# A change to a kernel

A Trainium2 kernel in raw Bass. Each change is traced through the code before it is run; then its result is given, and at the end why.

## The inputs

From the reference program:

~~~python
kernel_name = 'mk_early_fusion_d2_tok_img256_r4_d71518'
~~~

The reference program's inputs, by name, type and shape:

~~~text
x: float32 [16, 3, 128, 128]
txt: float32 [16, 128, 64]
L0_tok_W: float32 [64, 768]
L0_tok_b: float32 [64]
L0_attn_Wq: float32 [512, 64]
L0_attn_Wk: float32 [64, 64]
L0_attn_Wv: float32 [64, 64]
L0_attn_Wo: float32 [64, 512]
L0_ffn_Wg: float32 [64, 8]
L0_ffn_bg: float32 [8]
L0_ffn_W1: float32 [8, 64, 128]
L0_ffn_b1: float32 [8, 128]
L0_ffn_W2: float32 [8, 128, 64]
L0_ffn_b2: float32 [8, 64]
L1_attn_slow_W: float32 [1296, 64]
L1_attn_out_W: float32 [64, 256]
L1_attn_ln_g: float32 [64]
L1_attn_ln_b: float32 [64]
L1_ffn_attention_mask: float32 [8, 1, 1, 1024]
L1_ffn_wr: float32 [64, 1]
L1_ffn_br: float32 [1]
L1_ffn_w1: float32 [64, 256]
L1_ffn_b1: float32 [256]
L1_ffn_w2: float32 [256, 64]
L1_ffn_b2: float32 [64]
~~~

## The kernel

This version passes the check below. Parts that the changes do not touch are left out, as marked.

~~~python
import concourse.bass as bass
from concourse import mybir
from contextlib import ExitStack
F32 = mybir.dt.float32
F32R = mybir.dt.float32r
ALU = mybir.AluOpType
ACT = mybir.ActivationFunctionType
AXL = mybir.AxisListType
IMAGES, CHANNELS, SIDE, PATCH = 16, 3, 128, 16
GRID = SIDE // PATCH
D = 64
SEQ = GRID * GRID + 128
P = 128
TILES = IMAGES * SEQ // P
HEADS = 8
PAIRS = HEADS // 2
EXPERTS, HIDDEN = 8, 128
# ... lines 18 to 21 left out
FFN_HIDDEN = 256
KEPT = SEQ // 2 - 1
EPS = 1e-5
def token_mixer_kernel(nc, x, txt, tok_W, tok_b, Wq, Wk, Wv, Wo, Wg, bg, W1, b1, W2, b2, slow_W, out_W,
                       ln_g, ln_b, wr, br, w1, fb1, w2, fb2, out):
    ctx = ExitStack()
    with ctx:
        ps = ctx.enter_context(nc.psum_tensor("ps", [P, 8, 512], F32))
# ... lines 30 to 37 left out
        xn = sb("xn", [P, TILES, 2, D])
        ident = sb("ident", [P, P])
        stat = sb("stat", [P, 2, TILES])
        slowT = sb("slowT", [D, HEADS, 162])
        WoutT = sb("WoutT", [P, 2, D])
        b1T = sb("b1T", [P, EXPERTS])
        fb1T = sb("fb1T", [P, 2])
        bg_sb = sb("bg_sb", [P, EXPERTS])
        tokb_sb = sb("tokb_sb", [P, D])
# ... lines 47 to 50 left out
        fb2_sb = sb("fb2_sb", [P, D])
        FW1, FWR, FWG = 0, FFN_HIDDEN, FFN_HIDDEN + P
        fsplit = sb("fsplit", [P, FFN_HIDDEN + P + EXPERTS], F32R)
# ... lines 54 to 56 left out
        Nh = early("Nh", [P, HEADS, P], F32R)
        WvT = early("WvT", [P, P], F32R)
        W1s = early("W1s", [P, EXPERTS, HIDDEN], F32R)
        W1_raw = early("W1_raw", [P, EXPERTS, HIDDEN])
        fraw = early("fraw", [P, FFN_HIDDEN + P + EXPERTS])
# ... lines 62 to 71 left out
        slowA = early("slowA", [96, HEADS, D])
        slowB = early("slowB", [66, HEADS, D])
        outW_raw = early("outW_raw", [D, 256])
        b1_raw = early("b1_raw", [EXPERTS, HIDDEN])
        fb1_raw = early("fb1_raw", [2, P])
        embed = Place()
        tokW_raw = embed("tokW_raw", [D, CHANNELS * PATCH * PATCH])
        tokWT = embed("tokWT", [CHANNELS * PATCH, PATCH, D])
        pixels = embed("pixels", [CHANNELS * PATCH, IMAGES * GRID * SIDE])
        embed.stack.close()
        attn = Place()
        cen = attn("cen", [P, TILES, D])[:, :, :]
        sq = attn("sq", [P, TILES, D])[:, :, :]
# ... lines 85 to 117 left out
        xT = fast("xT", [D, TILES * P])
# ... lines 119 to 128 left out
        hsT = fast("hsT", [P, 2, SEQ])
        fast.stack.close()
        late = Place()
        xTH3 = late("xTH3", [P, TILES * P], F32R)
        xTL3 = late("xTL3", [P, TILES * P], F32R)
        cen3 = late("cen3", [P, TILES, D])[:, :, :]
        sq3 = late("sq3", [P, TILES, D])[:, :, :]
# ... lines 136 to 145 stand in the diff
        late.stack.close()
        def sem(name):
            return ctx.enter_context(nc.semaphore(name))
        ld_attn, ld_slow, ld_tok, ld_image, ld_text, ld_rep, ld_moe, ld_ffn, ld_bias = (
            sem(n) for n in ("ld_attn", "ld_slow", "ld_tok", "ld_image", "ld_text", "ld_rep", "ld_moe", "ld_ffn", "ld_bias"))
        ld_image = [sem(f"ld_image{c}") for c in range(4)]
        ident_set, masks_set, b2_set = sem("ident_set"), sem("masks_set"), sem("b2_set")
        wr_set, split_high, split_low = sem("wr_set"), sem("split_high"), sem("split_low")
        tokw_ready, tokw_evac, embed_ready = sem("tokw_ready"), sem("tokw_evac"), sem("embed_ready")
        wt_ready, wt_evac, wt2_ready, wt2_evac = sem("wt_ready"), sem("wt_evac"), sem("wt2_ready"), sem("wt2_evac")
        vec = sem("vec")
        var_ready, std_ready = sem("var_ready"), sem("std_ready")
        norm_ready = sem("norm_ready")
        tr_ready, tr_evac_a, tr_evac_v = sem("tr_ready"), sem("tr_evac_a"), sem("tr_evac_v")
        qp_ready, qp_evac, score_ready, max_ready, exp_done, wos_ready, g_ready, g_evac, mix_ready, mix_used = (
            sem(n) for n in ("qp_ready", "qp_evac", "score_ready", "max_ready", "exp_done", "wos_ready", "g_ready",
                             "g_evac", "mix_ready", "mix_used"))
        gt_ready, gt_evac = sem("gt_ready"), sem("gt_evac")
        rinv_set, q_high, v_ready, v_evac = (sem(n) for n in ("rinv_set", "q_high", "v_ready", "v_evac"))
        gate_ready, mask_ready, maskT_ready, maskT_evac, bias_ready, bias_used = (
            sem(n) for n in ("gate_ready", "mask_ready", "maskT_ready", "maskT_evac", "bias_ready", "bias_used"))
        zero_set, pick_set, emask_ready, emask_evac = (sem(n) for n in ("zero_set", "pick_set", "emask_ready", "emask_evac"))
        up_ready, gelu_done, spread_ready, masked, down_done, yT_evac, y_ready, y_used = (
            sem(n) for n in ("up_ready", "gelu_done", "spread_ready", "masked", "down_done", "yT_evac", "y_ready", "y_used"))
        proj_ready, raw_ready, rk_in, rk_exp, pre_used, hs_ready, soft_in, soft_exp, hsT_ready, hsT_evac, mixo_ready, mixo_used = (
            sem(n) for n in ("proj_ready", "raw_ready", "rk_in", "rk_exp", "pre_used", "hs_ready", "soft_in",
                             "soft_exp", "hsT_ready", "hsT_evac", "mixo_ready", "mixo_used"))
        coef_prod, coef_used, query_ready, beta_ready, values_ready, ksum_ready = (
# ... lines 174 to 183 stand in the diff
        def in_range(s):
            return not isinstance(s, int) or 0 <= s < IMAGES
        def attention_loop(eng, step):
            for s in range(4):
                step(s, s % 2, s // 2)
            with eng.Fori(2, IMAGES // 2 - 1) as q:
                for e in range(2):
# ... lines 191 to 193 left out
        class Steps:
            def __init__(self, eng, s):
                self.eng, self.s, self.base, self.n = eng, s, 0, 0
            def then(self, ins):
                ins.then_inc(self.s, 1)
                self.n += 1
                self.eng.wait_ge(self.s, self.base + self.n)
        SLOW_BANKS = (0, 1, 4)
        EMASK_BANKS = (5, 6, 7, 0, 5, 6)
        SCALE = float(D // HEADS) ** -0.5
        def chunk(n):
            return (2 * (n // 3) - n % 3) % 3
        def columns(n, half):
            hd, r = 2 * (n // 3) + half, (n % 3 + half) % 3
            return (8 * r + hd - chunk(n)) // 3
        FEATURES = 5 * DH + 2
# ... lines 210 to 212 left out
        HALF_ROW = ROW // 2
        U_BANK, HS_BANK, OUT_BANK = 4, 6, 7
# ... lines 215 to 229 left out
        def query_parts(to, i):
            source = ps[:, i % 2, 0:2 * SEQ].rearrange("p (h r u) -> p h r u", h=2, r=3)
# ... lines 232 to 234 left out
        def f32(a):
            return a.bitcast(F32)
        block = ctx.enter_context(nc.Block())
        @block.sync
        def _(sp):
            sp.dma_start(tokW_raw[:, :], tok_W).then_inc(ld_tok, 16)
            pix_v = pixels[:, :].rearrange("p (n i w) -> p n i w", n=IMAGES, i=GRID)
            for n in range(IMAGES):
                for k in range(CHANNELS):
                    sp.dma_start(pix_v[PATCH * k:PATCH * k + PATCH, n, :, :], x[n, k, :, :].rearrange("(i y) w -> y i w", y=PATCH))\
                      .then_inc(ld_image[n // 4], 16)
            for half in range(2):
                rows_ = slice(D * half, D * half + D)
                sp.dma_start(W1_raw[rows_, :, :], W1.rearrange("e d k -> d e k")).then_inc(ld_moe, 16)
                sp.dma_start(fraw[rows_, FWG:FWG + EXPERTS], Wg).then_inc(ld_moe, 16)
                sp.dma_start(wr_raw[rows_, :], wr).then_inc(ld_moe, 16)
                sp.dma_start(fraw[rows_, FW1:FW1 + FFN_HIDDEN], w1).then_inc(ld_moe, 16)
# ... lines 252 to 261 stand in the diff
            pool.wait_ge(ident_set, 1)
            pool.affine_select(out=ident[:, :], in_=ident[:, :], compare_op=ALU.not_equal, fill=1.0, base=0,
                               pattern=[[-1, P]], channel_multiplier=1).then_inc(ident_set, 1)
            for c in range(8):
                pool.dma_start(b2rep[8 * c:8 * c + 8, :], b2).then_inc(ld_rep, 16)
            for dst, src in ((bg_sb, bg), (tokb_sb, tok_b), (g_sb, ln_g), (b_sb, ln_b), (br_sb, br), (fb2_sb, fb2)):
                pool.dma_start(dst[:, :], src.partition_broadcast(P)).then_inc(ld_bias, 16)
            pool.wait_ge(ld_rep, 8 * 16)
            pool.tensor_copy(b2blk[:, :, :], b2rep[:, :].unsqueeze(1).to_broadcast([D, 8, D])).then_inc(b2_set, 1)
            pool.wait_ge(b2_set, 1)
            pool.affine_select(out=b2blk[:, :, :], in_=b2blk[:, :, :], compare_op=ALU.is_ge, fill=0.0, base=0,
                               pattern=[[-8, 8], [0, D]], channel_multiplier=1).then_inc(b2_set, 1)
            pool.wait_ge(b2_set, 2)
            pool.affine_select(out=b2blk[:, :, :], in_=b2blk[:, :, :], compare_op=ALU.is_ge, fill=0.0, base=7,
# ... lines 276 to 278 left out
            def by_unit(a, n):
                return a.unsqueeze(1).to_broadcast([P, n, a.shape[1]])
            def values_and_keys(t):
                pool.wait_ge(beta_ready, t + 1)
                ut = UU[:, t, :].rearrange("p (r d) -> p r d", d=DH)
                pool.tensor_tensor(ut, ut, beta[t % 2][:, :, :].rearrange("p u c -> p (u c)").unsqueeze(2)
                                   .to_broadcast([P, BOTH, DH]), ALU.mult).then_inc(values_ready, 1)
# ... lines 286 to 294 left out
            def coef_products(t, c):
# ... lines 296 to 298 left out
                for i in range(n):
                    to = COEF1_ROWS[m % 2][:, i, :].rearrange("p (u d) -> p u d", d=DH)
                    ins = pool.tensor_tensor(to, KK[:, 4 * c + i, :].rearrange("p (u c d) -> p c u d", c=2, d=DH)[:, 0, :, :],
                                             QE1[t % 2][:, :, :], ALU.mult)
# ... lines 303 to 314 left out
                if t + 1 < IMAGES:
                    for c in range(min(2, coef_chunks(t + 2))):
                        coef_products(t + 1, c)
            pool.wait_ge(norm_ready, 4)
            masks = Steps(pool, masks_set)
            masks.then(pool.memset(earlier[:, :, :], 1.0))
            for rows_, k, base in ((slice(0, P), 0, 0), (slice(0, D), 1, P), (slice(D, P), 1, 0), (slice(0, P), 2, D)):
# ... lines 322 to 327 stand in the diff
                act.dma_start(Wq_raw[:, :, half, :], Wq.rearrange("(h k) c -> k h c", k=D)).then_inc(ld_attn, 16)
                act.dma_start(Wv_raw[:, half, :], Wv).then_inc(ld_attn, 16)
            act.dma_start(Wk_raw[:, :], Wk).then_inc(ld_attn, 16)
            act.dma_start(Wo_raw[:, :], Wo).then_inc(ld_attn, 16)
            act.dma_start(slowA[0:64, :, :], slow_W.rearrange("(h f) c -> f h c", h=HEADS)[0:64, :, :]).then_inc(ld_slow, 16)
            act.dma_start(slowA[64:96, :, :], slow_W.rearrange("(h f) c -> f h c", h=HEADS)[96:128, :, :]).then_inc(ld_slow, 16)
            act.dma_start(slowB[0:32, :, :], slow_W.rearrange("(h f) c -> f h c", h=HEADS)[64:96, :, :]).then_inc(ld_slow, 16)
            act.dma_start(slowB[32:66, :, :], slow_W.rearrange("(h f) c -> f h c", h=HEADS)[128:162, :, :]).then_inc(ld_slow, 16)
            act.dma_start(outW_raw[:, :], out_W).then_inc(ld_slow, 16)
            act.dma_start(b1_raw[:, :], b1).then_inc(ld_slow, 16)
            act.dma_start(fb1_raw[:, :], fb1.rearrange("(a k) -> a k", a=2)).then_inc(ld_slow, 16)
            hv = h[:, :, :].rearrange("p (q r) d -> p q r d", r=3)
            tv = txt.rearrange("(q two) s d -> two s q d", two=2)
# ... lines 341 to 349 stand in the diff
            act.wait_ge(wt_ready, 2)
            act.activation(WvT[:, :], ps[:, 7, 256:384], ACT.Copy).then_inc(split_high, 1)
            act.activation(WoT[:, 0:8, :], ps[:, 6, :], ACT.Copy).then_inc(wt_evac, 1)
            act.activation(WoT[:, 8:12, :], ps[:, 7, 0:256], ACT.Copy).then_inc(wt_evac, 1)
            act.activation(WoutT[:, :, :], ps[:, 7, 384:512], ACT.Copy).then_inc(wt_evac, 1)
            act.wait_ge(ld_moe, 10 * 16)
            act.activation(W1s[:, :, :], W1_raw[:, :, :], ACT.Copy).then_inc(split_high, 1)
            act.wait_ge(wr_set, 1)
            act.activation(fsplit[:, :], fraw[:, :], ACT.Copy).then_inc(split_high, 1)
            act.wait_ge(wt2_ready, 1)
            act.activation(b1T[:, :], ps[:, 5, 0:8], ACT.Copy).then_inc(wt2_evac, 1)
            act.activation(fb1T[:, :], ps[:, 5, 8:10], ACT.Copy).then_inc(wt2_evac, 1)
            for c in range(3):
                n = min(3, HEADS - 3 * c)
                act.activation(slowT[:, 3 * c:3 * c + n, :], ps[0:D, SLOW_BANKS[c], 0:162 * n], ACT.Copy).then_inc(wt2_evac, 1)
            def std(k):
                act.wait_ge(var_ready, k + 1)
                act.activation(stat[:, 1, :], stat[:, 1, :], ACT.Sqrt).then_inc(std_ready, 1)
            def split_xT(k, high):
                for c in range(6):
                    act.wait_ge(tr_ready, 6 * k + c + 1)
                    act.activation(high[:, 512 * c:512 * c + 512], ps[:, c, :], ACT.Copy).then_inc(tr_evac_a, 1)
            std(0)
            split_xT(0, xTH)
            def q_halves(b, e):
                wait(act, score_ready, b * 6 - 6)
                for i in range(PAIRS):
                    act.wait_ge(qp_ready, b * 4 + (i + 1))
                    for to, source in query_parts(Qs[e], i):
                        act.activation(to, source, ACT.Copy).then_inc(q_high, 1)
            def exps(b, e):
                wait(act, gt_ready, b - 1)
                wait(act, wos_ready, b - 1)
                for m in range(6):
                    act.wait_ge(max_ready, b * 6 + m + 1)
                    for s in range(2):
                        n = 2 * m + s
                        act.activation(probs[e][:, n, :], ps[:, 2 + m % 3, SEQ * s:SEQ * s + SEQ], ACT.Exp,
                                       bias=negmax[e][:, n:n + 1], accum_out=rowsum[e][:, n:n + 1]).then_inc(exp_done, 1)
            def evacuate_gt(b):
                act.wait_ge(gt_ready, b + 1)
                wait(act, g_ready, b)
                act.activation(GT01[:, :], ps[:, 6, 0:SEQ], ACT.Copy).then_inc(gt_evac, 1)
                act.activation(GT2[:, :], ps[0:D, 6, SEQ:2 * SEQ], ACT.Copy).then_inc(gt_evac, 1)
            def evacuate_g(b, e):
                act.wait_ge(g_ready, b + 1)
                wait(act, mix_ready, b - 1)
                act.activation(Glo[e][:, :, :], ps[:, 5, SEQ:2 * SEQ], ACT.Copy).then_inc(g_evac, 1)
                act.activation(Ghi[e][:, :, :], ps[0:D, 7, SEQ:2 * SEQ], ACT.Copy).then_inc(g_evac, 1)
            def attention_step(s, e, q):
                if in_range(s - 2):
                    evacuate_g(s - 2, e)
                if in_range(s + 1):
                    q_halves(s + 1, 1 - e)
                if in_range(s):
                    exps(s, e)
                if in_range(s - 1):
                    evacuate_gt(s - 1)
            q_halves(0, 0)
            attention_loop(act, attention_step)
            std(1)
            split_xT(1, xTH)
            act.wait_ge(maskT_ready, 3)
            for c in range(3):
                act.activation(maskT[:, c, :], ps[0:D, 1, P * c:P * c + P], ACT.Copy).then_inc(maskT_evac, 1)
            act.activation(pick[:, :, :], ident[:, 0:EXPERTS].unsqueeze(2).to_broadcast([P, EXPERTS, P]), ACT.Copy)\
               .then_inc(pick_set, 1)
            act.wait_ge(zero_set, 1)
            for c in range(6):
                act.wait_ge(emask_ready, c + 1)
                act.activation(expert_mask[0:EXPERTS, 512 * c:512 * c + 512], ps[0:EXPERTS, EMASK_BANKS[c], :], ACT.Copy)\
                   .then_inc(emask_evac, 1)
            def gelus(ch, before):
                for e in range(EXPERTS):
                    act.wait_ge(up_ready, ch * 8 + (e + 1))
                    act.wait_ge(down_done, ch * 8 + (e + 1))
                    act.activation(hid[e % 4], ps[:, e % 2, :], ACT.Gelu, bias=b1T[:, e:e + 1]).then_inc(gelu_done, 1)
                    if e == 1 and before:
                        summed_rows(ch - 1)
            def summed_rows(ch):
                act.wait_ge(down_done, ch * 8 + 12)
                act.wait_ge(y_ready, ch + 1)
                act.activation(yT[:, :], ps[0:D, 4, :], ACT.Copy).then_inc(yT_evac, 1)
# ... lines 433 to 467 left out
            for t in range(IMAGES):
# ... lines 469 to 473 left out
                if t:
                    act.wait_ge(u_sum, t)
                    act.activation(UU[:, t, :].rearrange("p (b r) -> p b r", b=2), ps[:, U_BANK:U_BANK + 2, 0:HALF_ROW],
                                   ACT.Copy).then_inc(u_evac, 1)
# ... lines 478 to 482 left out
                act.activation(hs[t % 2][:, :, :], ps[:, HS_BANK, 0:HALF_ROW].rearrange("p (u d) -> p u d", d=DH), ACT.Copy)\
# ... lines 484 to 486 left out
            split_xT(3, xTH3)
            with act.Fori(0, 3) as c2:
                for e in range(2):
                    ch = c2 * 2 + e
                    for a in range(2):
                        act.wait_ge(fup_ready, ch * 2 + a + 1)
# ... lines 493 to 498 stand in the diff
                return pe.matmul(o, lhsT, rhs, start=start, stop=stop)
            def tr(o, in_):
                k = in_.shape[0]
                return pe.transpose(o, in_, ident[0:k, 0:k])
            def mm_split(o, lhsT, high, low):
                mm(o, lhsT, high, stop=False)
                return mm(o, lhsT, low, start=False)
            pe.wait_ge(ident_set, 2)
            pe.wait_ge(ld_tok, 16)
# ... lines 508 to 513 stand in the diff
                          Wk_raw[:, :].unsqueeze(1).to_broadcast([D, 2, D]))
            last.then_inc(wt_ready, 1)
            for n in range(12):
                for half in range(2):
                    k = columns(n, half)
                    mm(ps[D * half:D * half + D, 6 + n // 8, D * (n % 8):D * (n % 8) + D], Wo_raw[:, k:k + 505:8], ident[0:D, 0:D])
            mm(ps[:, 7, 256:384], Wv_raw[:, :, :], ident[0:D, 0:D].unsqueeze(1).to_broadcast([D, 2, D]))
            pe.wait_ge(ld_slow, 7 * 16)
# ... lines 522 to 537 stand in the diff
            for hd in range(HEADS):
                c0 = 162 * (hd % 3)
                tr(ps[0:D, SLOW_BANKS[hd // 3], c0:c0 + 96], slowA[:, hd, :])
                last = tr(ps[0:D, SLOW_BANKS[hd // 3], c0 + 96:c0 + 162], slowB[:, hd, :])
            last.then_inc(wt2_ready, 1)
            pe.wait_ge(wt_evac, 3)
            pe.wait_ge(wt2_evac, 5)
            def transpose_x(k, src, rows_):
                pe.wait_ge(norm_ready, k + 1)
                for t in range(TILES):
                    last = tr(ps[0:rows_, t // 4, P * (t % 4):P * (t % 4) + P], src[:, t])
                    if t % 4 == 3:
                        last.then_inc(tr_ready, 1)
            transpose_x(0, xn, P)
            pe.wait_ge(tr_evac_v, 6)
            def queries(b, e):
                high, low = (x_[:, bass.ds(b * SEQ, SEQ)].rearrange("c (u r) -> c r u", r=3) for x_ in (xTH, xTL))
                for i in range(PAIRS):
                    wait(pe, qp_evac, b * 12 + (3 * i - 3))
                    for k in range(2):
                        last = mm_split(ps[:, i % 2, SEQ * k:SEQ * k + SEQ], Nh[:, 2 * i + k, :], high, low)
                    last.then_inc(qp_ready, 1)
            def scores(b, e, m):
                high, low = (x_[:, bass.ds(b * SEQ, SEQ)].rearrange("c (o j) -> c j o", j=3) for x_ in (xTH, xTL))
                pe.wait_ge(qp_evac, b * 12 + (3 * ((2 * m + 1) // 3) + 3))
                wait(pe, exp_done, b * 12 + (2 * m - 4))
                for s in range(2):
                    last = mm_split(ps[:, 2 + m % 3, SEQ * s:SEQ * s + SEQ], Qs[e][:, 2 * m + s, :, :], high, low)
                last.then_inc(score_ready, 1)
            def values(b):
                wait(pe, g_evac, b * 2)
                mm_split(ps[:, 5, 0:SEQ], WvT[:, :], xTH[:, bass.ds(b * SEQ, SEQ)], xTL[:, bass.ds(b * SEQ, SEQ)]).then_inc(v_ready, 1)
            def weigh(b, e, m):
# ... lines 571 to 573 left out
                for j, i in (divmod(2 * m, PAIRS), divmod(2 * m + 1, PAIRS)):
                    o = ps[D:P, 6, 0:SEQ] if j == 1 else ps[0:D, 6, SEQ * (j // 2):SEQ * (j // 2) + SEQ]
                    n = 3 * i + (2 * i - j) % 3
                    last = mm(o, WoS[e][:, n, :], probs[e][:, n, :], start=(i == 0), stop=(i == PAIRS - 1))
                if m == 5:
                    last.then_inc(gt_ready, 1)
            def turn(b):
# ... lines 581 to 584 left out
                mm(ps[:, 5, SEQ + P:2 * SEQ], GT2[:, 0:P], ident[0:D, 0:D])
                mm(ps[0:D, 7, SEQ:SEQ + P], GT01[:, P:SEQ], ident[:, :])
                mm(ps[0:D, 7, SEQ + P:2 * SEQ], GT2[:, P:SEQ], ident[0:D, 0:D]).then_inc(g_ready, 1)
            def mix(b, e):
                pe.wait_ge(g_evac, b * 2 + 2)
                mm(ps[:, 7, 0:SEQ], Vlo[e][:, :, :], Glo[e][:, :, :], stop=False)
                mm(ps[:, 7, 0:SEQ], Vhi[e][:, :, :], Ghi[e][:, :, :], start=False).then_inc(mix_ready, 1)
            def attention_step(s, e, q):
# ... lines 593 to 597 left out
                    mix(s - 2, e)
                if in_range(s - 1):
                    values(s - 1)
                for m in range(6):
                    if in_range(s):
                        scores(s, e, m)
                    if in_range(s - 1):
                        weigh(s - 1, 1 - e, m)
            queries(0, 0)
            attention_loop(pe, attention_step)
            transpose_x(1, xn, P)
            pe.wait_ge(tr_evac_v, 12)
            pe.wait_ge(split_low, 5)
            for t in range(TILES):
                o, wg = ps[:, 0, 8 * t:8 * t + 8], fsplit[:, FWG:FWG + EXPERTS]
                mm(o, xTH[:, P * t:P * t + P], wg, stop=False)
                last = mm(o, xTL[:, P * t:P * t + P], wg, start=False)
            last.then_inc(gate_ready, 1)
            pe.wait_ge(mask_ready, 1)
            for c in range(3):
                tr(ps[0:D, 1, P * c:P * c + P], mask[:, 8 * c:8 * c + 8, :]).then_inc(maskT_ready, 1)
            pe.wait_ge(b2_set, 3)
            for c in range(3):
                pe.wait_ge(maskT_evac, c + 1)
                mm(ps[:, 2 + c, :], maskT[:, c, :], b2blk[:, :, :]).then_inc(bias_ready, 1)
            pe.wait_ge(bias_used, 3)
            for c in range(6):
                if c >= 4:
                    pe.wait_ge(emask_evac, c - 3)
                for i in range(4):
                    last = tr(ps[0:EXPERTS, EMASK_BANKS[c], P * i:P * i + P], mask[:, 4 * c + i, :])
                last.then_inc(emask_ready, 1)
# ... lines 630 to 640 left out
            def rows(ch):
                pe.wait_ge(yT_evac, ch + 2)
                pe.wait_ge(y_used, ch + 1)
                for i in range(4):
                    last = mm(ps[:, 5, D * i:D * i + D], yT[:, P * i:P * i + P], ident[0:D, 0:D])
# ... lines 646 to 672 left out
            def project(t):
                wait(pe, raw_ready, 10 * t)
                here, there = xT[:, SEQ * t:SEQ * t + P], xT[:, SEQ * t + P:SEQ * t + SEQ]
                for b in range(2):
                    last = mm(ps[:, b, 0:3 * FEATURES], here, slowT[:, 3 * b:3 * b + 3, :])
# ... lines 678 to 680 left out
                for half in range(2):
                    rows_, hd = slice(D * half, D * half + D), 4 * half
                    mm(ps[rows_, 0, 2 * FEATURES:3 * FEATURES], there, slowT[:, hd, :])
                    last = mm(ps[rows_, 1, 0:3 * FEATURES], there, slowT[:, hd + 1:hd + 4, :])
                last.then_inc(proj_ready, 1)
            def sum_update(t):
                wait(pe, u_evac, t - 1)
                for c in range(sum_chunks(t)):
                    m = sums_before(t, False) + c
                    pe.wait_ge(prod_ready, m + 1)
                    for i in range(min(2, t - 2 * c)):
                        for half in range(2):
                            last = mm(ps[:, U_BANK + half, 0:HALF_ROW], ident[:, :],
# ... lines 694 to 697 left out
                for half in range(2):
                    last = mm(ps[:, U_BANK + half, 0:HALF_ROW], ident[:, :],
                              UU[:, t, HALF_ROW * half:HALF_ROW * half + HALF_ROW], start=False)
                last.then_inc(u_sum, 1)
            def sum_reading(t):
                wait(pe, hs_ready, t)
                for c in range(sum_chunks(t + 1)):
# ... lines 705 to 707 left out
                    for i in range(n):
                        row = SUM_ROWS[m % 3][:, i, :].rearrange("p (u c d) -> p c u d", c=2, d=DH)
                        for memory in range(2):
                            last = mm(ps[:, HS_BANK, 0:HALF_ROW], ident[:, :], row[:, memory, :, :],
                                      start=(c == 0 and i == 0 and memory == 0), stop=(2 * c + i == t and memory == 1))
                    last.then_inc(summed, 1)
            def output_rows(t):
                pe.wait_ge(hs_ready, t + 1)
                wait(pe, mixo_used, 2 * t)
                for c in range(3):
                    last = tr(ps[:, OUT_BANK, P * c:P * c + P], hs[t % 2][:, 4 * c:4 * c + 4, :])
# ... lines 719 to 721 left out
                if t % 2 == 0:
                    parts = ((o[:, 0:D], 0, P), (o[0:D, D:2 * D], P, SEQ))
                else:
                    parts = ((o[D:P, 0:D], 0, D), (o[:, D:2 * D], D, SEQ))
                for o_, c0, c1 in parts:
                    for c in range(2):
                        last = mm(o_, hsT[:, c, c0:c1], WoutT[:, c, :], start=(c == 0), stop=(c == 1))
                last.then_inc(mixo_ready, 1)
# ... lines 730 to 737 left out
                sum_reading(t)
            output_rows(IMAGES - 1)
            transpose_x(3, xn, P)
            pe.wait_ge(tr_evac_v, 15 + 6)
            pe.wait_ge(ld_ffn, 16)
            for c in range(6):
                mm_split(ps[:, c, :], fsplit[:, FWR:FWR + P], xTH3[:, 512 * c:512 * c + 512], xTL3[:, 512 * c:512 * c + 512])\
# ... lines 745 to 750 stand in the diff
                             xTL3[:, bass.ds(ch * 512, 512)]).then_inc(fup_ready, 1)
            def fdown(ch, e, c2):
                pe.wait_ge(fgelu_done, ch * 2 + 2)
                pe.wait_ge(fy_free, c2 * 2 + 1)
                for s in range(4):
                    for a in range(2):
                        last = mm(ps[:, 4 + e, D * s:D * s + D], fhid[e][:, a, P * s:P * s + P], w2_sb[:, a, :],
                                  start=(a == 0), stop=(a == 1))
                last.then_inc(fdown_ready, 1)
            fup(0, 0)
            with pe.Fori(0, 2) as c2:
                for e in range(2):
                    fup(c2 * 2 + (e + 1), 1 - e)
                    fdown(c2 * 2 + e, e, c2)
            fup(5, 1)
            fdown(4, 0, 2)
            fdown(5, 1, 2)
# ... lines 768 to 787 stand in the diff
                dve.wait_ge(embed_ready, c + 1)
                for half in range(2):
                    s = slice(D * half, D * half + D)
                    st.then(dve.tensor_tensor(hv[s, 4 * c:4 * c + 4, half, :], ps[s, 2 + c, 0:256].rearrange("p (q d) -> p q d", d=D),
                                              tokb_sb[s, :].unsqueeze(1).to_broadcast([D, 4, D]), ALU.add))
            dve.wait_ge(ld_text, 3 * 16)
            def spread(a):
                return a.unsqueeze(2).to_broadcast([P, TILES, D])
            def layer_norm(k, src, dst, cen, sq):
                st.then(dve.tensor_reduce(stat[:, 0, :], src, axis=AXL.X, op=ALU.add))
                st.then(dve.tensor_scalar(stat[:, 0, :], stat[:, 0, :], 1.0 / D, None, ALU.mult))
                st.then(dve.tensor_tensor(cen, src, spread(stat[:, 0, :]), ALU.subtract))
                st.then(dve.tensor_tensor(sq, cen, cen, ALU.mult))
                st.then(dve.tensor_reduce(stat[:, 1, :], sq, axis=AXL.X, op=ALU.add))
                dve.tensor_scalar(stat[:, 1, :], stat[:, 1, :], 1.0 / D, EPS, ALU.mult, ALU.add).then_inc(var_ready, 1)
                dve.wait_ge(std_ready, k + 1)
                st.then(dve.reciprocal(stat[:, 0, :], stat[:, 1, :]))
                scale = spread(stat[:, 0, :])
                for i in range(2 if len(dst.shape) == 4 else 1):
                    st.then(dve.tensor_tensor(dst[:, :, i, :] if len(dst.shape) == 4 else dst, cen, scale, ALU.mult))
            def split_xT(k, seen, high, low):
                for c in range(6):
                    dve.wait_ge(tr_evac_a, seen + c + 1)
# ... lines 811 to 816 stand in the diff
                for i in range(PAIRS):
                    dve.wait_ge(q_high, b * 12 + (3 * i + 3))
                    for to, source in query_parts(Qs[e], i):
                        dve.tensor_tensor(to[lo], source[lo], f32(to[lo]), ALU.subtract).then_inc(qp_evac, 1)
            def maxima(b, e):
                wait(dve, exp_done, b * 12 - 12)
                for m in range(6):
                    dve.wait_ge(score_ready, b * 6 + m + 1)
                    dve.tensor_reduce(negmax[e][:, 2 * m:2 * m + 2],
                                      ps[:, 2 + m % 3, 0:2 * SEQ].rearrange("p (h s) -> p h s", h=2), axis=AXL.X,
                                      op=ALU.max, negate=True).then_inc(max_ready, 1)
            def evacuate_v(b, e):
                dve.wait_ge(v_ready, b + 1)
                wait(dve, mix_ready, b - 1)
                for dst, p0, c in ((Vlo[e][0:D, :, :], 0, 0), (Vlo[e][D:P, :, :], D, 1), (Vhi[e][:, :, :], 0, 2)):
                    dve.tensor_copy(dst, ps[p0:p0 + D, 5, D * c:D * c + D].unsqueeze(1).to_broadcast([D, 2, D])).then_inc(v_evac, 1)
            def scale_weights(b, e):
                dve.wait_ge(exp_done, b * 12 + 12)
                wait(dve, wos_ready, b)
                dve.reciprocal(rinv[:, :], rowsum[e][:, :]).then_inc(rinv_set, 1)
# ... lines 837 to 840 left out
            def residual(b, q, e):
                dve.wait_ge(mix_ready, b + 1)
                own, other = slice(D * e, D * e + D), slice(D - D * e, P - D * e)
# ... lines 844 to 978 left out
            def add_out(t):
                dve.wait_ge(mixo_ready, t + 1)
                q, e = t // 2, t % 2
                if e == 0:
                    parts = ((slice(0, P), 3 * q, 0), (slice(0, D), 3 * q + 1, D))
                else:
                    parts = ((slice(D, P), 3 * q + 1, 0), (slice(0, P), 3 * q + 2, D))
# ... lines 986 to 1035 left out
            layer_norm(4, h[:, :, :], xn[:, :, :, :], cen3, sq3)
            dve.sem_inc(norm_ready, 1)
            st.then(dve.tensor_tensor(h[:, :, :], h[:, :, :], x1, ALU.add))
            split_xT(3, 15, xTH3, xTL3)
            for c in range(6):
                dve.wait_ge(wcol_ready, c + 1)
                dve.tensor_scalar(wcols[:, 512 * c:512 * c + 512], ps[:, c, :], br_sb[:, 0:1], None, ALU.add).then_inc(rank_vec, 1)
            dve.wait_ge(rank_vec, 6)
            dve.wait_ge(masks_set, 5)
# ... lines 1045 to 1077 stand in the diff
def kernel(**inputs):
    import numpy as _np
    import concourse.bacc as _bacc
    from concourse import mybir as _mybir
    from concourse.bass_utils import run_bass_kernel_spmd as _run
    nc = _bacc.Bacc("TRN2", target_bir_lowering=False, num_devices=1)
    arrays, args = {}, []
    for name in _INS:
        a = _np.ascontiguousarray(inputs[name])
        arrays[f"in_{name}_dram"] = a
        args.append(nc.dram_tensor(f"in_{name}_dram", a.shape, _mybir.dt.from_np(a.dtype), kind="ExternalInput").ap())
    result = nc.dram_tensor("out_0_dram", (IMAGES, SEQ, D), F32, kind="ExternalOutput").ap()
# ... lines 1090 to 1092 left out
~~~

## The check

Each version is built for the chip and then run in the instruction-level simulator with its race detector on. The run must end, and the outputs must be finite and agree with the reference within bounds. A version can fail by a data race, a semaphore race, a deadlock, NaN or inf, wrong values, a read of memory that it has not written, or a refusal by the build. The simulator fills memory that was never written with NaN and refuses most reads of bytes that still belong to an earlier tile. The race detector takes semaphore waits and drains, with what follows from them, as order. Queue order serves between TensorE's matmuls and transposes, except in the row-tile case below; on another engine it does not order a compute instruction's write after an earlier compute instruction's read, whatever the distance. It also counts as data races, when nothing orders them, two engines on one PSUM bank and 32-partition quadrant, reads included; two matmuls from different row tiles of one tiling mode into one bank and quadrant; and two Pool instructions in which different Q7 cores both read or both write the same 16 partitions, the cores being counted from each operand's start partition. A wait on an engine's compute instruction covers its earlier compute instructions. Most reads of SBUF or PSUM bytes last written under another tensor's name are refused, padding included.

## Change 1, to the kernel above

~~~diff
--- before.py
+++ after.py
@@ -136,10 +136,10 @@
         wcols = late("wcols", [P, TILES * P])[:, :]
         wdiag = late("wdiag", [P, TILES, P])[:, :, :]
         earlier = late("earlier", [P, 3, SEQ])
-        tie = late("tie", [P, SEQ])[:, :]
-        over = late("over", [P, SEQ])[:, :]
+        tie = late("tie", [P, 4, SEQ])
+        over = late("over", [P, 4, SEQ])
         fhid = [late(f"fhid{i}", [P, 2, 512]) for i in range(2)]
-        fy = late("fy", [P, 4, D])[:, :, :]
+        fy = late("fy", [P, TILES, D])
         wtok = late("wtok", [P, TILES])
         rank = late("rank", [P, TILES])
         wkeep = late("wkeep", [P, TILES])
@@ -174,10 +174,10 @@
             sem(n) for n in ("coef_prod", "coef_used", "query_ready", "beta_ready", "values_ready", "ksum_ready"))
         keys_ready, gram_prod, gram_used, prod_ready, summed, u_sum, u_evac = (
             sem(n) for n in ("keys_ready", "gram_prod", "gram_used", "prod_ready", "summed", "u_sum", "u_evac"))
-        wcol_ready, rank_vec, fup_ready, fgelu_done, fdown_ready, fy_vec, out_ready, stored = (
-            sem(n) for n in ("wcol_ready", "rank_vec", "fup_ready", "fgelu_done", "fdown_ready", "fy_vec",
+        wcol_ready, rank_vec, fup_ready, fgelu_done, fdown_ready, out_ready, stored = (
+            sem(n) for n in ("wcol_ready", "rank_vec", "fup_ready", "fgelu_done", "fdown_ready",
                              "out_ready", "stored"))
-        fy_free = sem("fy_free")
+        fy_free, fy_biased = sem("fy_free"), sem("fy_biased")
         def wait(eng, s, value):
             if not (isinstance(value, int) and value <= 0):
                 eng.wait_ge(s, value)
@@ -252,10 +252,10 @@
                 sp.dma_start(W2_sb[:, :, half, :], W2.rearrange("e k d -> k e d")).then_inc(ld_moe, 16)
             sp.dma_start(w2_sb[:, :, :], w2.rearrange("(a k) d -> k a d", a=2)).then_inc(ld_ffn, 16)
             out_t = out.rearrange("b s d -> (b s) d").rearrange("(t p) d -> p t d", p=P)
-            with sp.Fori(0, 6) as ch:
-                sp.wait_ge(out_ready, ch + 1)
-                sp.dma_start(out_t[:, bass.ds(ch * 4, 4), :], h[:, bass.ds(ch * 4, 4), :]).then_inc(stored, 16)
-            sp.wait_ge(stored, 6 * 16)
+            for c in range(3):
+                sp.wait_ge(out_ready, c + 1)
+                sp.dma_start(out_t[:, 8 * c:8 * c + 8, :], h[:, 8 * c:8 * c + 8, :]).then_inc(stored, 16)
+            sp.wait_ge(stored, 3 * 16)
         @block.gpsimd
         def _(pool):
             pool.memset(ident[:, :], 0.0).then_inc(ident_set, 1)
@@ -322,6 +322,9 @@
                 m = earlier[rows_, k, :]
                 masks.then(pool.affine_select(out=m, in_=m, compare_op=ALU.is_gt, fill=0.0, base=base,
                                               pattern=[[-1, SEQ]], channel_multiplier=1))
+            pool.wait_ge(fy_free, 7)
+            pool.tensor_tensor(fy[:, :, :], fy[:, :, :], fb2_sb[:, :].unsqueeze(1).to_broadcast([P, TILES, D]), ALU.add)\
+                .then_inc(fy_biased, 1)
         @block.scalar
         def _(act):
             for half in range(2):
@@ -341,9 +344,6 @@
             act.dma_start(hv[D:P, :, 0, :], tv[0, 0:D, :, :]).then_inc(ld_text, 16)
             act.dma_start(hv[0:D, :, 1, :], tv[0, D:P, :, :]).then_inc(ld_text, 16)
             act.dma_start(hv[:, :, 2, :], tv[1, :, :, :]).then_inc(ld_text, 16)
-            act.wait_ge(tokw_ready, 1)
-            for c in range(2):
-                act.activation(tokWT[:, 8 * c:8 * c + 8, :], ps[0:CHANNELS * PATCH, c, :], ACT.Copy).then_inc(tokw_evac, 1)
             act.wait_ge(wt_ready, 1)
             for c in range(2):
                 act.activation(Nh[:, 4 * c:4 * c + 4, :], ps[:, 4 + c, :], ACT.Copy, scale=SCALE).then_inc(split_high, 1)
@@ -493,6 +493,8 @@
                         act.wait_ge(fdown_ready, c2 * 2 + 1)
                         act.activation(fhid[e][:, a, :], ps[:, 2 * e + a, :], ACT.Gelu_apprx_tanh, bias=fb1T[:, a:a + 1])\
                            .then_inc(fgelu_done, 1)
+                    act.wait_ge(fdown_ready, ch + 2)
+                    act.activation(fy[:, bass.ds(ch * 4, 4), :], ps[:, 4 + e, 0:4 * D], ACT.Copy).then_inc(fy_free, 1)
         @block.tensor
         def _(pe):
             def mm(o, lhsT, rhs, start=True, stop=True):
@@ -508,6 +510,16 @@
             for px in range(PATCH):
                 last = tr(ps[0:CHANNELS * PATCH, px // 8, D * (px % 8):D * (px % 8) + D], tokW_raw[:, px:CHANNELS * 256:PATCH])
             last.then_inc(tokw_ready, 1)
+            pe.wait_ge(tokw_evac, 2)
+            for q in range(8):
+                if q % 2 == 0:
+                    pe.wait_ge(ld_image[q // 2], 4 * CHANNELS * 16)
+                for px in range(PATCH):
+                    c0 = 2 * GRID * SIDE * q + px
+                    last = mm(ps[:, 2 + q // 4, D * (q % 4):D * (q % 4) + D], pixels[:, c0:c0 + 127 * PATCH + 1:PATCH],
+                              tokWT[:, px, :], start=(px == 0), stop=(px == PATCH - 1))
+                if q % 4 == 3:
+                    last.then_inc(embed_ready, 1)
             pe.wait_ge(ld_attn, 6 * 16)
             for hd in range(HEADS):
                 last = mm(ps[:, 4 + hd // 4, P * (hd % 4):P * (hd % 4) + P], Wq_raw[:, hd, :, :],
@@ -522,16 +534,6 @@
             for c in range(2):
                 last = tr(ps[:, 7, 384 + D * c:448 + D * c], outW_raw[:, P * c:P * c + P])
             last.then_inc(wt_ready, 1)
-            pe.wait_ge(tokw_evac, 2)
-            for q in range(8):
-                if q % 2 == 0:
-                    pe.wait_ge(ld_image[q // 2], 4 * CHANNELS * 16)
-                for px in range(PATCH):
-                    c0 = 2 * GRID * SIDE * q + px
-                    last = mm(ps[:, 2 + q // 4, D * (q % 4):D * (q % 4) + D], pixels[:, c0:c0 + 127 * PATCH + 1:PATCH],
-                              tokWT[:, px, :], start=(px == 0), stop=(px == PATCH - 1))
-                if q % 4 == 3:
-                    last.then_inc(embed_ready, 1)
             pe.wait_ge(split_low, 2)
             tr(ps[:, 5, 0:8], b1_raw[:, :])
             tr(ps[:, 5, 8:10], fb1_raw[:, :])
@@ -745,6 +747,7 @@
                     .then_inc(wcol_ready, 1)
             pe.wait_ge(rank_vec, 6)
             pe.sem_inc(fdown_ready, 1)
+            pe.sem_inc(fy_free, 1)
             def fup(ch, e):
                 for a in range(2):
                     mm_split(ps[:, 2 * e + a, :], fsplit[:, FW1 + P * a:FW1 + P * a + P], xTH3[:, bass.ds(ch * 512, 512)],
@@ -768,20 +771,11 @@
         @block.vector
         def _(dve):
             st = Steps(dve, vec)
+            dve.wait_ge(tokw_ready, 1)
+            for c in range(2):
+                dve.tensor_copy(tokWT[:, 8 * c:8 * c + 8, :], ps[0:CHANNELS * PATCH, c, :]).then_inc(tokw_evac, 1)
             dve.wait_ge(ld_moe, 10 * 16)
             dve.tensor_copy(fraw[:, FWR:FWR + P], wr_raw[:, :].to_broadcast([P, P])).then_inc(wr_set, 1)
-            lo = slice(D, P)
-            dve.wait_ge(split_high, 2)
-            for c in range(2):
-                dve.scalar_tensor_tensor(out=Nh[lo, 4 * c:4 * c + 4, :].rearrange("p h c -> p (h c)"), in0=ps[lo, 4 + c, :],
-                                         scalar=SCALE, in1=f32(Nh[lo, 4 * c:4 * c + 4, :].rearrange("p h c -> p (h c)")),
-                                         op0=ALU.mult, op1=ALU.subtract).then_inc(split_low, 1)
-            dve.wait_ge(split_high, 3)
-            dve.wait_ge(wt_evac, 3)
-            dve.tensor_tensor(WvT[lo, :], ps[lo, 7, 256:384], f32(WvT[lo, :]), ALU.subtract).then_inc(split_low, 1)
-            dve.wait_ge(split_high, 5)
-            dve.tensor_tensor(W1s[lo, :, :], W1_raw[lo, :, :], f32(W1s[lo, :, :]), ALU.subtract).then_inc(split_low, 1)
-            dve.tensor_tensor(fsplit[lo, :], fraw[lo, :], f32(fsplit[lo, :]), ALU.subtract).then_inc(split_low, 1)
             dve.wait_ge(ld_bias, 6 * 16)
             hv = h[:, :, :].rearrange("p (q r) d -> p q r d", r=3)
             for c in range(2):
@@ -811,6 +805,18 @@
                     dve.tensor_tensor(low[:, 512 * c:512 * c + 512], ps[:, c, :], f32(high[:, 512 * c:512 * c + 512]),
                                       ALU.subtract).then_inc(tr_evac_v, 1)
             layer_norm(0, h[:, :, :], xn[:, :, :, :], cen, sq)
+            lo = slice(D, P)
+            dve.wait_ge(split_high, 2)
+            for c in range(2):
+                dve.scalar_tensor_tensor(out=Nh[lo, 4 * c:4 * c + 4, :].rearrange("p h c -> p (h c)"), in0=ps[lo, 4 + c, :],
+                                         scalar=SCALE, in1=f32(Nh[lo, 4 * c:4 * c + 4, :].rearrange("p h c -> p (h c)")),
+                                         op0=ALU.mult, op1=ALU.subtract).then_inc(split_low, 1)
+            dve.wait_ge(split_high, 3)
+            dve.wait_ge(wt_evac, 3)
+            dve.tensor_tensor(WvT[lo, :], ps[lo, 7, 256:384], f32(WvT[lo, :]), ALU.subtract).then_inc(split_low, 1)
+            dve.wait_ge(split_high, 5)
+            dve.tensor_tensor(W1s[lo, :, :], W1_raw[lo, :, :], f32(W1s[lo, :, :]), ALU.subtract).then_inc(split_low, 1)
+            dve.tensor_tensor(fsplit[lo, :], fraw[lo, :], f32(fsplit[lo, :]), ALU.subtract).then_inc(split_low, 1)
             dve.sem_inc(norm_ready, 1)
             split_xT(0, 0, xTH, xTL)
             def q_halves(b, e):
@@ -1045,33 +1051,28 @@
             st.then(dve.tensor_tensor(wdiag, wcols.rearrange("p (t j) -> p t j", j=P),
                                       ident[:, :].unsqueeze(1).to_broadcast([P, TILES, P]), ALU.mult))
             st.then(dve.tensor_reduce(wtok[:, :], wdiag, axis=AXL.X, op=ALU.add))
-            rv = Steps(dve, rank_vec)
             with dve.Fori(0, IMAGES // 2) as q:
-                rv.base, rv.n = q * 8 + 6, 0
-                for s, r, e, k in ((slice(0, P), 0, 0, 0), (slice(0, D), 1, 0, 1), (slice(D, P), 1, 1, 1), (slice(0, P), 2, 1, 2)):
+                parts = ((slice(0, P), 0, 0, 0), (slice(0, D), 1, 0, 1), (slice(D, P), 1, 1, 1), (slice(0, P), 2, 1, 2))
+                for i, (s, r, e, k) in enumerate(parts):
                     cols = wcols[s, bass.ds(q * 384 + SEQ * e, SEQ)]
                     own = wtok[s, bass.ds(q * 3 + r, 1)]
-                    rv.then(dve.scalar_tensor_tensor(out=tie[s, :], in0=cols, scalar=own, in1=earlier[s, k, :],
-                                                     op0=ALU.is_equal, op1=ALU.mult))
-                    rv.then(dve.scalar_tensor_tensor(out=over[s, :], in0=cols, scalar=own, in1=tie[s, :],
-                                                     op0=ALU.is_gt, op1=ALU.add, accum_out=rank[s, bass.ds(q * 3 + r, 1)]))
+                    dve.scalar_tensor_tensor(out=tie[s, i, :], in0=cols, scalar=own, in1=earlier[s, k, :],
+                                             op0=ALU.is_equal, op1=ALU.mult).then_inc(rank_vec, 1)
+                dve.wait_ge(rank_vec, q * 8 + 10)
+                for i, (s, r, e, k) in enumerate(parts):
+                    cols = wcols[s, bass.ds(q * 384 + SEQ * e, SEQ)]
+                    own = wtok[s, bass.ds(q * 3 + r, 1)]
+                    dve.scalar_tensor_tensor(out=over[s, i, :], in0=cols, scalar=own, in1=tie[s, i, :],
+                                             op0=ALU.is_gt, op1=ALU.add, accum_out=rank[s, bass.ds(q * 3 + r, 1)])\
+                       .then_inc(rank_vec, 1)
+                dve.wait_ge(rank_vec, q * 8 + 14)
             st.then(dve.scalar_tensor_tensor(out=wkeep[:, :], in0=rank[:, :], scalar=float(KEPT), in1=wtok[:, :],
                                              op0=ALU.is_lt, op1=ALU.mult))
-            dve.sem_inc(fy_free, 1)
-            dve.sem_inc(fy_vec, 1)
-            fs = Steps(dve, fy_vec)
-            with dve.Fori(0, 3) as c2:
-                fs.base, fs.n = c2 * 4 + 1, 0
-                for e in range(2):
-                    ch = c2 * 2 + e
-                    dve.wait_ge(fdown_ready, ch + 2)
-                    fs.then(dve.tensor_tensor(fy, ps[:, 4 + e, 0:4 * D].rearrange("p (s d) -> p s d", d=D),
-                                              fb2_sb[:, :].unsqueeze(1).to_broadcast([P, 4, D]), ALU.add))
-                    dve.sem_inc(fy_free, 1)
-                    fs.then(dve.tensor_tensor(fy, fy, wkeep[:, bass.ds(ch * 4, 4)].unsqueeze(2).to_broadcast([P, 4, D]), ALU.mult))
-                    a = h[:, bass.ds(ch * 4, 4), :]
-                    dve.tensor_tensor(a, a, fy, ALU.add).then_inc(out_ready, 1)
-                    dve.wait_ge(out_ready, ch + 1)
+            dve.wait_ge(fy_biased, 1)
+            for c in range(3):
+                t8 = slice(8 * c, 8 * c + 8)
+                st.then(dve.tensor_tensor(fy[:, t8, :], fy[:, t8, :], wkeep[:, t8].unsqueeze(2).to_broadcast([P, 8, D]), ALU.mult))
+                dve.tensor_tensor(h[:, t8, :], h[:, t8, :], fy[:, t8, :], ALU.add).then_inc(out_ready, 1)
 _INS = ['x', 'txt', 'L0_tok_W', 'L0_tok_b', 'L0_attn_Wq', 'L0_attn_Wk', 'L0_attn_Wv', 'L0_attn_Wo', 'L0_ffn_Wg',
         'L0_ffn_bg', 'L0_ffn_W1', 'L0_ffn_b1', 'L0_ffn_W2', 'L0_ffn_b2', 'L1_attn_slow_W', 'L1_attn_out_W',
         'L1_attn_ln_g', 'L1_attn_ln_b', 'L1_ffn_wr', 'L1_ffn_br', 'L1_ffn_w1', 'L1_ffn_b1', 'L1_ffn_w2', 'L1_ffn_b2']
~~~

### Trace

**Step 1. The hunks in order.**
- Late buffers: `tie` and `over` become [P,4,SEQ], `fy` becomes [P,TILES,D].
- Semaphores: `fy_vec` goes, `fy_biased` comes.
- SP: three stores of eight tiles replace a loop of six stores of four (`out_ready`, `stored`).
- Pool: a new wait on `fy_free` 7 and one add of `fb2_sb` into `fy`, incrementing `fy_biased`.
- ACT head: the wait on `tokw_ready` and the two tokWT copies leave.
- ACT tail: after the gelus of each chunk, a wait on `fdown_ready` and a copy of bank 4+e into `fy`, incrementing `fy_free`.
- PE head: the patch embedding (banks 2, 3, `embed_ready`) moves ahead of the Wq products.
- PE tail: `pe.sem_inc(fy_free, 1)` is added.
- DVE head: tokWT copies arrive; the subtractions that increment `split_low` move behind `layer_norm(0, ...)`.
- DVE tail: ranks in two groups of four; the output in three chunks.

**Step 2. Space.** SEQ is 64 + 128 = 192 and TILES is 16·192/128 = 24. `tie` and `over` grow by 2304 bytes each, `fy` by 5120, so 9728 bytes per partition in the late place. The left-out lines hide the whole total. The printed late tensors come to roughly 84 KiB, which leaves no visible pressure.

**Step 3. The tokWT copies on DVE.** PE transposes into banks 0 and 1 and increments `tokw_ready`. DVE starts with `dve.wait_ge(tokw_ready, 1)`, then two copies, each incrementing `tokw_evac`. PE's `pe.wait_ge(tokw_evac, 2)` needs both. Meanwhile PE writes no bank. VectorE may read PSUM and write SBUF, and the first 48 partitions match on both sides. These copies wait only on PE, which itself waits only on `ident_set` and `ld_tok`. No cycle here.

**Step 4. The embedding ahead of the Wq products.** For q = 0, 2, 4, 6 PE waits on an image semaphore at 4·3·16 = 192, which SP reaches with twelve DMAs. At q = 3 and 7 it increments `embed_ready`, to 1 and 2. DVE reads bank 2 after 1 and bank 3 after 2. The Wq products that follow use banks 4 and 5, the Wo ones 6 and 7, so no bank is shared with DVE's reads. `wt_ready` then rises to 1 and 2 with only load waits in between on the printed lines.

**Step 5. The subtractions behind the layer norm.** What do they gate? They increment `split_low`: two for Nh, one for WvT, one for W1s, one for fsplit, five in all. PE has, after the Wo and outW work, `pe.wait_ge(split_low, 2)`, and only past it the transposes of `b1_raw`, `fb1_raw` and the slow weights, the last of which carries `last.then_inc(wt2_ready, 1)`. So `wt2_ready` needs `split_low` at 2, for bank 5 must be free of Nh's data.

In the old text DVE reached the Nh subtractions after `wr_set`, with only `split_high` 2 to wait for. In the new text it reaches them after `layer_norm(0, h[:, :, :], xn[:, :, :, :], cen, sq)` returns.

**Step 6. What that layer norm needs.** With k = 0 it increments `var_ready`, then does `dve.wait_ge(std_ready, k + 1)`, that is `std_ready` at 1. The printed source of `std_ready` is ACT's `std(k)`, whose first call is `std(0)`. Where does `std(0)` stand on ACT? The order there is: Nh copies after `wt_ready` 1; WvT, WoT, WoutT after `wt_ready` 2; W1s after `ld_moe`; fsplit after `wr_set`; then `act.wait_ge(wt2_ready, 1)`, the b1T, fb1T and slowT copies; then `std(0)`. The diff leaves that order alone.

**Step 7. The three queues by hand.**
- ACT: `split_high` climbs 2 (Nh), 3 (WvT), `wt_evac` 3, `split_high` 4 (W1s), 5 (fsplit, as DVE sets `wr_set` early). It stops at `wt2_ready` ≥ 1, value 0.
- PE: embedding done, `wt_ready` 2, stops at `split_low` ≥ 2, value 0.
- DVE: embedding sums into `h`, text loaded, reduce, mean, centre, square, reduce, `var_ready` 1, stops at `std_ready` ≥ 1, value 0; the Nh subtractions sit behind.

ACT waits on PE, PE on DVE, DVE on ACT. Does another path break it? `split_low` has no printed incrementer ahead of the layer norm: the diff removes that block from the head, and its five increments match PE's later `pe.wait_ge(split_low, 5)`. `wt2_ready` has one printed increment, behind PE's blocked wait. Each engine takes its own stream in order, and the Trainium skill's overview has the engines meeting only through semaphores, with no means of running `std(0)` past a blocked ACT wait. The cycle stands on every schedule.

**Step 8. Anything met sooner?** Pool and SP reach their loads and early constants as before. DVE's copy into `fraw` after `ld_moe` 160 comes before ACT's fsplit read through `wr_set`. Nothing printed before the stall has an unordered pair.

**Step 9. The tail, briefly.** `fy_free` starts at 1 from PE; `fdown` for c2 = 0, 1, 2 asks 1, 3, 5, and ACT's six copies bring it to 7, which Pool awaits. ACT's chunk ch waits for `fdown_ready` ch + 2, with PE's inc giving the one: chunk 0 needs 2, chunk 5 needs 7. The counts agree, and the next `fup` is queued ahead of each `fdown`, so PE does not starve. Ranks: `rank_vec` starts at 6; trip 0 waits 10 and 14, trip 7 waits 66 and 70, each covering four instructions. `out_ready` is 3 in total, and SP waits 1, 2, 3. Pool's add touches SBUF only, in place on equal partitions. This part closes, but it is not reached.

**Step 10. Weighing.** The only fault found is the ring `wt2_ready` → `split_low` → `std_ready` → `wt2_ready`, at the very start of the kernel and independent of timing. The forecast is a hang, with ACT, PE and DVE each held at a wait whose semaphore still reads 0.

Verdict before the run: it deadlocks (chance of passing: 2 in 100).

### Result

The version deadlocked.

~~~text
DeadlockException: Deadlock detected!
simulate(): machine quiescent with 58 timeline(s) still parked — deadlock:
  core 0 I-113: parked on SemWait { wait: SyncWait { sync_type: semaphore, id: 197, ant_name: Some("out_ready"), wait_mode: sem_ge_imm, wait_value: Some(1), wait_reg: None }, receive_overhead_ns: 0 }
  core 0 I-147: parked on SemWait { wait: SyncWait { sync_type: semaphore, id: 142, ant_name: Some("mix_used"), wait_mode: sem_ge_imm, wait_value: Some(32), wait_reg: None }, receive_overhead_ns: 35 }
  core 0 I-1859: parked on SemWait { wait: SyncWait { sync_type: semaphore, id: 118, ant_name: Some("split_low"), wait_mode: sem_ge_imm, wait_value: Some(2), wait_reg: None }, receive_overhead_ns: 29 }
[cut]
~~~

## Trying a fix

Step 7 found this ring. I-1859 is PE's `pe.wait_ge(split_low, 2)`; I-113, SP on `out_ready` 1, merely follows. The message is cut before ACT and DVE. One repair is to supply `std_ready` before ACT waits for `wt2_ready`; moving `std(0)` keeps DVE's new order.

~~~diff
--- before.py
+++ after.py
@@ -357,4 +357,8 @@
             act.wait_ge(wr_set, 1)
             act.activation(fsplit[:, :], fraw[:, :], ACT.Copy).then_inc(split_high, 1)
+            def std(k):
+                act.wait_ge(var_ready, k + 1)
+                act.activation(stat[:, 1, :], stat[:, 1, :], ACT.Sqrt).then_inc(std_ready, 1)
+            std(0)
             act.wait_ge(wt2_ready, 1)
             act.activation(b1T[:, :], ps[:, 5, 0:8], ACT.Copy).then_inc(wt2_evac, 1)
@@ -363,12 +367,8 @@
                 n = min(3, HEADS - 3 * c)
                 act.activation(slowT[:, 3 * c:3 * c + n, :], ps[0:D, SLOW_BANKS[c], 0:162 * n], ACT.Copy).then_inc(wt2_evac, 1)
-            def std(k):
-                act.wait_ge(var_ready, k + 1)
-                act.activation(stat[:, 1, :], stat[:, 1, :], ACT.Sqrt).then_inc(std_ready, 1)
             def split_xT(k, high):
                 for c in range(6):
                     act.wait_ge(tr_ready, 6 * k + c + 1)
                     act.activation(high[:, 512 * c:512 * c + 512], ps[:, c, :], ACT.Copy).then_inc(tr_evac_a, 1)
-            std(0)
             split_xT(0, xTH)
             def q_halves(b, e):
~~~

DVE reaches `var_ready` 1 from loads, `embed_ready` and its own work. ACT then gives `std_ready` 1, having already brought `split_high` to 5 and `wt_evac` to 3, so DVE raises `split_low` and PE gives `wt2_ready`. No count or space changes. The remaining risk is storage: `cen` is now written possibly before PE reads `Wq_raw`, whose allocation is left out but likely separate. The tail counts also agree, so passing is likely. Chance of passing: 85 in 100.

The patched version passed the check.

The pass confirms that `std(0)` ahead of the `wt2_ready` wait opens the ring, and bears out the storage the forecast called likely separate, a guess at left-out lines; the patched version was not run on a chip. The patch cures the fault and keeps every line of the change. ACT's `b1T`, `fb1T` and `slowT` copies now come after the first layer norm's variance. The change already asks this of them, since they wait for `wt2_ready`, which needs the `split_low` counts that DVE raises behind that norm. Splitting `layer_norm` so that the Nh subtractions stand before `dve.wait_ge(std_ready, k + 1)` is another repair.

## Why change 1 failed

The deciding rule is from the code and the Trainium skill's overview: each engine runs its own stream and meets the others only through semaphores, so a ring of waits cannot clear.

In the earlier passing kernel the same ACT and PE waits stood; the Nh subtractions preceded the layer norm on DVE and protected them.

A chip would stall at the same waits (not run): the skill's hang page lists unsatisfiable waits as a cause of hangs.

The trace in hindsight. The forecast was right. Step 7 decided it, walking the three queues to the stops that step 5 and step 6 prepared.

Step 2 is false in one number: "roughly 84 KiB". The printed late tensors sum to 84512 bytes, about 82.5 KiB; the growth of 9728 bytes is right.

Step 2's space doubt rests on left-out lines. The patched version keeps the enlarged buffers and the new tail and passes, which settles that doubt and bears out step 9, in the simulator only. Step 8's clean prefix rested on printed lines alone, and the passing run showed no race there. The trace named no second fault, and none appeared.

To carry over. When a block that raises a semaphore is moved behind a call on the same engine, open that call, list its waits, and follow each incrementer back through its own engine's queue to see whether it stands behind a wait that needs the moved block.
